# A change to a kernel

A Trainium2 kernel in Tile for eight cores. Each change is traced through the code before it is run; then its result is given, and at the end why.

## The inputs

From the reference program:

~~~python
kernel_name = 'mk_seq_postln_d1_jaxref_r8_14a54f'
~~~

The reference program's inputs, by name, type and shape, before any split over the cores:

~~~text
L0_attn_hidden_states: bfloat16 [2, 512, 512]
L0_attn_Wq: bfloat16 [512, 4096]
L0_attn_Wk: bfloat16 [512, 1024]
L0_attn_Wv: bfloat16 [512, 1024]
L0_attn_Wo: bfloat16 [4096, 512]
L0_ffn_W_base: bfloat16 [512, 512]
L0_ffn_b_base: bfloat16 [512]
L0_ffn_W_router: bfloat16 [8, 512]
L0_ffn_b_router: bfloat16 [8]
L0_ffn_lora_A: bfloat16 [8, 512, 16]
L0_ffn_lora_B: bfloat16 [8, 16, 512]
~~~

## The kernel

This version passes the check below.

~~~python
import contextlib
import itertools
import concourse.bass as bass
import concourse.tile as tile
from concourse import mybir
from concourse.libnrt import PhysicalAddress, get_dma_mask_from_physical, logical_to_physical_core_id
BF = mybir.dt.bfloat16
F32 = mybir.dt.float32
ALU = mybir.AluOpType
ACT = mybir.ActivationFunctionType
AX = mybir.AxisListType
S, C, D = 512, 512, 128
SCALE = D ** -0.5
EPS = 1e-5
HG = ("core_b", "hbm")
ALL = ("core_a", "core_b", "hbm")
def input_shard_spec():
    return {
        "L0_attn_hidden_states": ("core_a", None, None),
        "L0_attn_Wq": (None, HG),
        "L0_attn_Wk": (None, HG),
        "L0_attn_Wv": (None, HG),
        "L0_attn_Wo": (HG, None),
        "L0_ffn_W_base": (ALL, None),
        "L0_ffn_W_router": (ALL, None),
        "L0_ffn_lora_A": (ALL, None, None),
    }
ORDER = """
v.1 v.3 k.0 K.0@A V.1@D C q.0.1 q.0.2 q.0.3 q.0.0 Q.0.1@D V.3@A D Q.0.2@D Q.0.0@A k.1 Q.0.3@D s.2.0.0 K.1@A
s.3.0.2 s.2.0.2 s.1.0.0 l s.0.0.0 c.2.0.0 s.1.0.1 e.2.0.0 c.1.0.0 e.1.0.0 c.2.0.2 c.3.0.2 e.2.0.2 e.3.0.2
c.0.0.0 q.1.0 c.1.0.1 s.2.0.1 q.1.1 s.3.0.1 Q.1.0@A c.3.0.1 e.1.0.1 e.0.0.0 Q.1.1@A s.3.0.3 q.1.2 q.1.3
e.3.0.1 c.2.0.1 s.3.0.0 b Q.1.2@D c.3.0.3 e.2.0.1 m.2.0.2 m.1.0.1 m.0.0.0 v.0 Q.1.3@A e.3.0.3 s.3.1.3 c.3.0.0
s.3.1.1 B@A e.3.0.0 V.0@A L s.3.1.2 c.3.1.3 v.2 s.3.1.0 s.2.1.0 s.2.1.1 m.3.0.3 c.3.1.1 e.3.1.3 V.2@A e.3.1.1
c.3.1.2 s.2.1.2 a.3.0.0 c.3.1.0 c.2.1.2 c.2.1.0 e.3.1.2 e.3.1.0 z.3.0.0 a.3.0.1 m.3.1.3 e.2.1.2 z.3.0.1 g
m.2.1.2 a.2.0.0 c.2.1.1 z.2.0.0 a.2.0.1 e.2.1.0 gr gi.1 n.3.0.1 gl z.2.0.1 n.3.0.0 s.1.1.0 a.3.1.0 n.2.0.1
a.3.1.1 e.2.1.1 a.1.0.0 z.3.1.1 z.3.1.0 n.2.0.0 t.3.0 a.1.0.1 a.2.1.1 z.1.0.0 a.2.1.0 n.3.1.1 n.3.1.0 n.1.0.0
s.0.1.0 z.1.0.1 s.1.1.1 o.3.0@A t.3.1 c.0.1.0 w.3.0 z.2.1.0 o.3.1@A e.0.1.0 c.1.1.1 n.2.1.0 m.0.1.0 a.0.0.1
w.3.1 e.1.1.1 t.2.0 a.0.0.0 c.1.1.0 n.1.0.1 z.2.1.1 e.1.1.0 o.2.0@A n.2.1.1 m.1.1.1 z.0.0.1 z.0.0.0 a.0.1.0
a.0.1.1 a.1.1.0 z.0.1.0 z.0.1.1 n.0.0.1 a.1.1.1 t.1.0 z.1.1.1 z.1.1.0 n.0.1.0 o.1.0@A p.3 gi.2 w.2.0 n.0.0.0
t.2.1 o.2.1@A w.1.0 gi.3 n.1.1.0 n.1.1.1 t.1.1 t.0.0 w.2.1 gi.0 o.1.1@A x.3 n.0.1.1 p.2 o.0.0@D x.2 w.1.1
t.0.1 at.A.0 p.1 ck wc.0.0.1 o.0.1@A wc.0.0.0 wc.0.1.1 xt.A.0@D wc.0.1.0 at.A.1 sq.A.0 x.1 at.A.2 pc.0.1
sq.A.1 xt.A.2@A sq.A.2 pc.0.0 x.0 xt.A.1@D rz.A mq.A rs.A y.A.0 y.A.1 za.A zb.A at.B.0 rq.A dg.A rh.A sq.B.0
xt.B.0@A zc.A fm rz.B zd.A ze.A mq.B ff@D hT.A rh.B gm.A fs res.A hw.A rs.B ep.A lb.A rq.B yt.B ye.B@A za.B
zb.B dg.B b2.A zc.B yb.B a2.A zd.B ze.B hT.B gm.B r2.A nm.A hw.B lb.B b2.B n2.A@A a2.B sh.A ep.B r2.B n2.B
sh.B
""".split()
BANKS = (
    "0123456701234570612345607432604531762041537061243560212650473620615703412567340156"
)
def kernel(tc, ins, outs):
    nc = tc.nc
    x_d = ins["L0_attn_hidden_states"][0]
    out = outs[0]
    PSUM = bass.MemoryType.PSUM
    with (
        tc.tile_pool(name="const", bufs=1) as cp,
        tc.tile_pool(name="pt", bufs=20) as ptp,
        tc.tile_pool(name="work", bufs=2) as wp,
        contextlib.ExitStack() as stack,
    ):
        psum = [stack.enter_context(tc.tile_pool(name=f"ps{k}", bufs=1, space=PSUM)) for k in range(8)]
        turn = itertools.chain((int(k) for k in BANKS), itertools.cycle(range(8)))
        def bank(shape, dt=F32):
            return psum[next(turn)].tile(shape, dt, name="bank")
        def copy(eng, out, in_):
            if eng == "A":
                nc.scalar.copy(out=out, in_=in_)
            else:
                nc.vector.tensor_copy(out=out, in_=in_)
        def ctile(shape, dt, name):
            return cp.tile(shape, dt, name=name)
        ident = ctile([128, 128], BF, "ident")
        nc.gpsimd.memset(ident[:], 1.0)
        nc.gpsimd.affine_select(out=ident[:], in_=ident[:], pattern=[[-1, 128]], compare_op=ALU.is_equal,
                                fill=0.0, base=0, channel_multiplier=1)
        nc.scalar.preload_act_table_set("natural_log_exp_and_others")
        warm = ctile([128, 128], BF, "warm")
        nc.vector.memset(warm[:], 0.0)
        x_sb = ctile([128, 4, C], BF, "x_sb")
        x_r = x_d.rearrange("(t p) c -> p t c", p=128)
        wk = ctile([128, 4, 256], BF, "wk")
        wv = ctile([128, 4, 256], BF, "wv")
        wq = ctile([128, 4, 1024], BF, "wq")
        wq_r = ins["L0_attn_Wq"].rearrange("(t p) n -> p t n", p=128)
        for t in range(4):
            (nc.sync if t % 2 == 0 else nc.scalar).dma_start(out=x_sb[:, t:t + 1, :], in_=x_r[:, t:t + 1, :])
        ld = nc.sync.dma_start
        ld(out=wv[:], in_=ins["L0_attn_Wv"].rearrange("(t p) n -> p t n", p=128))
        ld(out=wk[:], in_=ins["L0_attn_Wk"].rearrange("(t p) n -> p t n", p=128))
        ld(out=wq[:, :, 0:256], in_=wq_r[:, :, 0:256])
        ld(out=wq[:, :, 256:512], in_=wq_r[:, :, 256:512])
        ld(out=wq[:, :, 512:1024], in_=wq_r[:, :, 512:1024])
        wn = ctile([65, C], BF, "wn")
        ld(out=wn[0:64], in_=ins["L0_ffn_W_base"][:, :])
        ld(out=wn[64:65], in_=ins["L0_ffn_W_router"][:, :])
        lA = ctile([128, 4, 16], BF, "lA")
        ld(out=lA[:], in_=ins["L0_ffn_lora_A"].rearrange("e (t p) r -> p (e t) r", p=128))
        wo = ctile([128, 8, C], BF, "wo")
        ld(out=wo[:], in_=ins["L0_attn_Wo"].rearrange("(h p) n -> p h n", p=128))
        lB = ctile([128, C], BF, "lB")
        ld(out=lB[:], in_=ins["L0_ffn_lora_B"].rearrange("e r o -> (e r) o"))
        bb = ctile([128, C], BF, "bb")
        ld(out=bb[:], in_=ins["L0_ffn_b_base"][:].rearrange("(o n) -> o n", o=1).to_broadcast([128, C]))
        br = ctile([128, 8], BF, "br")
        ld(out=br[:], in_=ins["L0_ffn_b_router"][:].rearrange("(o n) -> o n", o=1).to_broadcast([128, 8]))
        pid = nc.partition_id()
        avg = ctile([128, 128], BF, "avg")
        nc.vector.memset(avg[:], 1.0 / C)
        eps = ctile([128, 1], F32, "eps")
        nc.vector.memset(eps[:], EPS)
        sel = ctile([128, 32], BF, "sel")
        nc.gpsimd.memset(sel[:], 0.0)
        for k in range(4):
            nc.gpsimd.affine_select(out=sel[:], in_=sel[:], pattern=[[-64, 2], [-1, 16]],
                                    compare_op=ALU.not_equal, fill=1.0, base=-16 * k, channel_multiplier=1)
        v_sb = ctile([128, 4, 2, 129], BF, "v_sb")
        nc.vector.memset(v_sb[:, :, :, 128:129], 1.0)
        xT = ctile([128, 4, S], BF, "xT")
        kT = ctile([128, 2, S], BF, "kT")
        qT = ctile([128, 2, 4, 4, 128], BF, "qT")
        oT = ctile([128, 8, 4, 128], BF, "oT")
        o_all = ctile([128, 4, 8, 128], BF, "o_all")
        r_all = ctile([128, 4, 8], F32, "r_all")
        pay = ctile([128, 324], BF, "pay")
        fw = ctile([128, 8, 324], BF, "fw")
        wbT = ctile([128, 4, C], BF, "wbT")
        lora = ctile([128, 4, 128], BF, "lora")
        router = ctile([128, 4, 10], BF, "router")
        nc.gpsimd.memset(router[:, :, 8:9], 1.0 / C)
        nc.gpsimd.memset(router[:, :, 9:10], -1.0 / C)
        wmean = ctile([65, 1], F32, "wmean")
        invk = ctile([128, 8], F32, "invk")
        for j in range(8):
            nc.gpsimd.memset(invk[:, j:j + 1], 1.0 / (j + 1))
        zero8 = ctile([128, 8], F32, "zero8")
        nc.gpsimd.memset(zero8[:], 0.0)
        ones_c = ctile([128, 1], BF, "ones_c")
        nc.gpsimd.memset(ones_c[:], 1.0)
        parts = [ctile([128, C], BF, f"part{i}") for i in range(4)]
        recv = [ctile([128, C], BF, f"recv{i}") for i in range(4)]
        phases = {"A": [3, 2, 1], "B": [0]}
        pieces = {f: [(32 * s, 32 * s + 32) for s in range(len(qs))] for f, qs in phases.items()}
        gath_all = ctile([128, 8, C], BF, "gath")
        nc.vector.memset(gath_all[:], 0.0)
        gath, row = {}, 0
        for f in phases:
            gath[f] = [gath_all[row + a:row + b] for a, b in pieces[f]]
            row += 32 * len(phases[f])
        flags = ctile([1, 32], BF, "flags")
        every = ctile([1, 8, 32], BF, "every")
        anybad = ctile([1, 1], mybir.dt.int32, "anybad")
        bad = ctile([128, 32], BF, "bad")
        P = {}
        ET = mybir.EngineType
        def x_trans(t):
            ps = bank([128, 4, 128], BF)
            for c in range(4):
                nc.tensor.transpose(ps[:, c], x_sb[:, t, c * 128:(c + 1) * 128], ident[:])
            copy("DA"[t % 2], xT[:, :, t * 128:(t + 1) * 128], ps[:])
        def v_mm(t):
            ps = P["v", t] = bank([128, 2, 128])
            for c in range(4):
                nc.tensor.matmul(ps[:], lhsT=xT[:, c, t * 128:(t + 1) * 128], rhs=wv[:, c, :], start=c == 0, stop=c == 3)
        def v_copy(t, eng):
            copy(eng, v_sb[:, t, :, 0:128], P["v", t][:])
        def k_mm(g):
            ps = P["k", g] = bank([128, S])
            for c in range(4):
                nc.tensor.matmul(ps[:], lhsT=wk[:, c, g * 128:(g + 1) * 128], rhs=xT[:, c, :], start=c == 0, stop=c == 3)
        def k_copy(g, eng):
            copy(eng, kT[:, g, :], P["k", g][:])
        def q_mm(g, h):
            ps = P["q", g, h] = bank([128, 4, 128])
            hh = g * 4 + h
            for c in range(4):
                nc.tensor.matmul(ps[:], lhsT=wq[:, c, hh * 128:(hh + 1) * 128], rhs=xT[:, c, :], start=c == 0, stop=c == 3)
        def q_copy(g, h, eng):
            copy(eng, qT[:, g, :, h, :], P["q", g, h][:])
        def s_mm(i, g, j):
            ps = P["s", i, g, j] = bank([128, 4, 128])
            nc.tensor.matmul(ps[:], lhsT=kT[:, g, j * 128:(j + 1) * 128], rhs=qT[:, g, i], start=True, stop=True)
        def s_clamp(i, g, j):
            ps = P["s", i, g, j]
            nc.vector.tensor_scalar(out=ps[:], in0=ps[:], scalar1=60.0 / SCALE, scalar2=-85.0 / SCALE, op0=ALU.min, op1=ALU.max)
        def s_exp(i, g, j):
            pt = P["p", i, g, j] = ptp.tile([128, 4, 128], BF, name="pt")
            nc.scalar.activation(out=pt[:], in_=P["s", i, g, j][:], func=ACT.Exp, scale=SCALE)
        def s_mask(i, g, j):
            pt = P["p", i, g, j]
            nc.gpsimd.affine_select(out=pt[:], in_=pt[:], pattern=[[0, 4], [1, 128]], compare_op=ALU.is_ge,
                                    fill=0.0, base=0, channel_multiplier=-1)
        def av_mm(i, g, p):
            av = P["a", i, g, p] = bank([128, 2, 129])
            for h in range(2):
                for j in range(i + 1):
                    nc.tensor.matmul(av[:, h], lhsT=P["p", i, g, j][:, p * 2 + h, :], rhs=v_sb[:, j, g, :], start=j == 0, stop=j == i)
        def av_recip(i, g, p):
            h = g * 4 + p * 2
            nc.vector.reciprocal(out=r_all[:, i, h:h + 2], in_=P["a", i, g, p][:, :, 128])
        def av_norm(i, g, p):
            av, h = P["a", i, g, p], g * 4 + p * 2
            nc.vector.tensor_tensor(out=o_all[:, i, h:h + 2, :], in0=av[:, :, 0:128],
                                    in1=r_all[:, i, h:h + 2].unsqueeze(2).to_broadcast([128, 2, 128]), op=ALU.mult)
        def o_trans(i, g):
            ps = P["t", i, g] = bank([128, 4, 128], BF)
            for h in range(4):
                nc.tensor.transpose(ps[:, h], o_all[:, i, g * 4 + h, :], ident[:])
        def o_copy(i, g, eng):
            copy(eng, oT[:, g * 4:(g + 1) * 4, i, :], P["t", i, g][:])
        def wo_mm(i, half, src=oT):
            if half == 0:
                P["w", i] = bank([128, C])
            for h in range(half * 4, half * 4 + 4):
                nc.tensor.matmul(P["w", i][:], lhsT=src[:, h, i, :], rhs=wo[:, h, :], start=h == 0, stop=h == 7)
        def wo_part(i):
            nc.vector.scalar_tensor_tensor(out=parts[i][:], in0=x_sb[:, i, :], scalar=0.25, in1=P["w", i][:], op0=ALU.mult, op1=ALU.add)
        def wo_mm_cols(i, heads, cols):
            if heads == 0:
                P["w", i, cols] = bank([128, 256])
            for h in range(heads * 4, heads * 4 + 4):
                nc.tensor.matmul(P["w", i, cols][:], lhsT=oT[:, h, i, :], rhs=wo[:, h, cols * 256:(cols + 1) * 256], start=h == 0, stop=h == 7)
        def wo_part_cols(i, cc_):
            cs = slice(cc_ * 256, (cc_ + 1) * 256)
            nc.vector.scalar_tensor_tensor(out=parts[i][:, cs], in0=x_sb[:, i, cs], scalar=0.25, in1=P["w", i, cc_][:], op0=ALU.mult, op1=ALU.add)
        def wo_send(i):
            inc = cc.remote_dma_broadcast_einops(recv[i][:], parts[i][:], remote_sem=cc.sems[i], rearrange="R (S a) f -> S (R a) f")
            cc.wait_inc(cc.sems[i], inc, acquire=[recv[i][:]])
        def w_mean():
            junk = wp.tile([65, C], BF, name="junk")
            nc.scalar.activation(out=junk[:], in_=wn[:], func=ACT.Copy, scale=1.0 / C, accum_out=wmean[:])
        def w_center():
            nc.vector.tensor_scalar(out=wn[:], in0=wn[:], scalar1=wmean[:], scalar2=None, op0=ALU.subtract)
        def w_trans():
            P["b"] = bank([128, 4, 66], BF)
            for c in range(4):
                nc.tensor.transpose(P["b"][:, c, 0:65], wn[:, c * 128:(c + 1) * 128], ident[0:65, 0:65])
        def w_copy(eng):
            copy(eng, pay[:, 0:260].rearrange("p (c o) -> p c o", c=4), P["b"][:, :, 0:65])
        def lora_mean():
            P["l"] = bank([128, 16])
            for c in range(4):
                nc.tensor.matmul(P["l"][:], lhsT=avg[:], rhs=lA[:, c], start=c == 0, stop=c == 3)
        def lora_center():
            nc.vector.tensor_tensor(out=pay[:, 260:324].rearrange("p (t r) -> p t r", t=4), in0=lA[:],
                                    in1=P["l"][:].unsqueeze(1).to_broadcast([128, 4, 16]), op=ALU.subtract)
        def w_send():
            inc = cc.remote_dma_broadcast_einops(fw[:], pay[:], remote_sem=cc.sems[9], repeat="R p f -> S p R f")
            cc.wait_inc(cc.sems[9], inc, acquire=[fw[:]])
        def lora_unpack():
            nc.gpsimd.tensor_copy(out=lora[:].rearrange("p c (e r) -> p e c r", e=8),
                                  in_=fw[:, :, 260:324].rearrange("p e (c r) -> p e c r", c=4))
        def router_unpack():
            nc.gpsimd.tensor_copy(out=router[:, :, 0:8].rearrange("p c e -> p e c"),
                                  in_=fw[:, :, 0:260].rearrange("p e (c o) -> p e c o", c=4)[:, :, :, 64])
        def w_resid(c):
            nc.gpsimd.tensor_copy(out=wbT[:, c, :].rearrange("p (e o) -> p e o", e=8), in_=fw[:, :, c * 65:c * 65 + 64])
            blk = wbT[:, c, c * 128:(c + 1) * 128]
            nc.gpsimd.tensor_tensor(out=blk, in0=blk, in1=ident[:], op=ALU.add)
        class Ffn:
            def __init__(self, f, qs, gath, sem):
                self.f, self.qs, self.gath, self.sem = f, qs, gath, sem
                self.T = 32 * len(qs)
            def at_mm(self, s):
                if s == 0:
                    self.pt = bank([128, 4, 128])
                for c in range(4):
                    nc.tensor.matmul(self.pt[:, c, s * 32:s * 32 + 32], lhsT=recv[self.qs[s]][:, c * 128:(c + 1) * 128],
                                     rhs=sel[:], start=True, stop=True)
            def xt_copy(self, s, eng):
                if s == 0:
                    self.xt = wp.tile([128, 4, 128], BF, name="xt")
                cs = slice(s * 32, s * 32 + 32)
                copy(eng, self.xt[:, :, cs], self.pt[:, :, cs])
            def square(self, s):
                if s == 0:
                    self.x2 = wp.tile([128, 4, 128], BF, name="x2")
                cs = slice(s * 32, s * 32 + 32)
                nc.scalar.activation(out=self.x2[:, :, cs], in_=self.pt[:, :, cs], func=ACT.Square)
            def mean_sq(self):
                T, pz = self.T, self.pz
                self.r3 = wp.tile([128, 6], F32, name="r3")
                self.mq = mq = wp.tile([128, 2], F32, name="mq")
                nc.vector.scalar_tensor_tensor(out=mq[:T, 1:2], in0=pz[:T, 8:9], scalar=pz[:T, 9:10], in1=eps[:T], op0=ALU.mult, op1=ALU.add)
            def rstd(self):
                T, r3 = self.T, self.r3
                nc.scalar.activation(out=r3[:T, 3:4], in_=self.pz[:T, 10:11], func=ACT.Ln, bias=self.mq[:T, 1:2])
                nc.scalar.activation(out=r3[:T, 1:2], in_=r3[:T, 3:4], func=ACT.Exp, scale=-0.5)
            def std(self):
                T, r3 = self.T, self.r3
                nc.scalar.activation(out=r3[:T, 2:3], in_=r3[:T, 3:4], func=ACT.Exp, scale=0.5)
            def eps2(self):
                T, r3 = self.T, self.r3
                self.ep = wp.tile([128, 1], F32, name="ep")
                nc.gpsimd.tensor_scalar(out=self.ep[:T], in0=r3[:T, 2:3], scalar1=r3[:T, 2:3], scalar2=EPS, op0=ALU.mult, op1=ALU.mult)
            def diag(self):
                T = self.T
                self.dg = dg = wp.tile([128, 128], BF, name="dg")
                nc.gpsimd.tensor_scalar(out=dg[:T, :T], in0=ident[:T, :T], scalar1=self.r3[:T, 2:3], scalar2=None, op0=ALU.mult)
            def rz_mm(self):
                T = self.T
                self.pz = pz = bank([128, 11])
                for c in range(4):
                    nc.tensor.matmul(pz[:T, 0:10], lhsT=self.xt[:, c, 0:T], rhs=router[:, c], start=c == 0, stop=c == 3)
                for c in range(4):
                    nc.tensor.matmul(pz[:T, 10:11], lhsT=self.x2[:, c, 0:T], rhs=router[:, c, 8:9], start=c == 0, stop=c == 3)
            def rh_mm(self):
                self.ph = ph = bank([128, 128])
                for c in range(4):
                    nc.tensor.matmul(ph[:, 0:self.T], lhsT=lora[:, c], rhs=self.xt[:, c, 0:self.T], start=c == 0, stop=c == 3)
            def h_copy(self):
                self.hT = wp.tile([128, 128], F32, name="hT")
                nc.scalar.copy(out=self.hT[:, 0:self.T], in_=self.ph[:, 0:self.T])
            def logits(self):
                T = self.T
                self.z = wp.tile([128, 8], F32, name="z")
                nc.vector.scalar_tensor_tensor(out=self.z[:T], in0=self.pz[:T, 0:8], scalar=self.r3[:T, 1:2], in1=br[:T], op0=ALU.mult, op1=ALU.add)
            def sort(self):
                self.zs = wp.tile([128, 8], F32, name="zs")
                nc.vector.max(out=self.zs[:self.T], in_=self.z[:self.T])
            def scan(self):
                T = self.T
                self.cum = wp.tile([128, 8], F32, name="cum")
                nc.vector.tensor_tensor_scan(out=self.cum[:T], data0=self.zs[:T], data1=zero8[:T], initial=-1.0, op0=ALU.add, op1=ALU.add)
            def thresh(self):
                T = self.T
                self.tau = wp.tile([128, 1], F32, name="tau")
                tj = wp.tile([128, 8], F32, name="tj")
                nc.vector.tensor_tensor_reduce(out=tj[:T], in0=self.cum[:T], in1=invk[:T], scale=1.0, scalar=-3.0e38,
                                               op0=ALU.mult, op1=ALU.max, accum_out=self.tau[:T])
            def weights(self):
                T = self.T
                self.we = we = wp.tile([128, 8, 16], BF, name="we")
                nc.vector.tensor_scalar(out=we[:T], in0=self.z[:T].unsqueeze(2).to_broadcast([T, 8, 16]), scalar1=self.tau[:T], scalar2=0.0,
                                        op0=ALU.subtract, op1=ALU.max)
            def y_mm(self, half):
                if half == 0:
                    self.py = bank([128, C])
                for c in range(half * 2, half * 2 + 2):
                    nc.tensor.matmul(self.py[:self.T], lhsT=self.xt[:, c, 0:self.T], rhs=wbT[:, c, :], start=c == 0, stop=False)
            def yt_mm(self):
                T = self.T
                self.pyt = bank([128, 4, 128])
                for m in range(4):
                    for c in range(4):
                        nc.tensor.matmul(self.pyt[:, m, 0:T], lhsT=wbT[:, c, m * 128:(m + 1) * 128], rhs=self.xt[:, c, 0:T], start=c == 0, stop=c == 3)
            def yt_copy(self, eng):
                self.yt = wp.tile([128, 4, 128], BF, name="yt")
                copy(eng, self.yt[:, :, 0:self.T], self.pyt[:, :, 0:self.T])
            def yb_mm(self):
                T = self.T
                self.py = bank([128, C])
                nc.tensor.matmul(self.py[:T], lhsT=self.dg[:T, :T], rhs=bb[:T], start=True, stop=False)
                for m in range(4):
                    nc.tensor.matmul(self.py[:T, m * 128:(m + 1) * 128], lhsT=self.yt[:, m, 0:T], rhs=ident[:], start=False, stop=False)
            def bias_mm(self):
                T = self.T
                nc.tensor.matmul(self.py[:T], lhsT=self.dg[:T, :T], rhs=bb[:T], start=False, stop=False)
            def gate_mm(self):
                T = self.T
                self.pw = bank([128, 128])
                nc.tensor.matmul(self.pw[:, 0:T], lhsT=self.we[:T].rearrange("p e r -> p (e r)"), rhs=ident[:T, :T], start=True, stop=True)
            def gate(self):
                T = self.T
                self.hw = wp.tile([128, 128], BF, name="hw")
                nc.vector.tensor_tensor(out=self.hw[:, 0:T], in0=self.hT[:, 0:T], in1=self.pw[:, 0:T], op=ALU.mult)
            def lora_mm(self):
                nc.tensor.matmul(self.py[:self.T], lhsT=self.hw[:, 0:self.T], rhs=lB[:], start=False, stop=True)
            def stats2(self, eng="D"):
                T, py = self.T, self.py
                self.eng2 = eng
                if eng == "D":
                    self.st2 = wp.tile([128, 6], F32, name="st2")
                    nc.vector.bn_stats(out=self.st2[:T], in_=py[:T])
                else:
                    self.mv2 = mv = wp.tile([128, 2], F32, name="mv2")
                    junk = wp.tile([128, C], BF, name="junk2")
                    nc.scalar.activation(out=junk[:T], in_=py[:T], func=ACT.Copy, scale=-1.0 / C, accum_out=mv[:T, 0:1])
                    nc.scalar.activation(out=junk[:T], in_=py[:T], func=ACT.Square, bias=mv[:T, 0:1], accum_out=mv[:T, 1:2])
            def aggr2(self):
                T = self.T
                self.mv2 = wp.tile([128, 2], F32, name="mv2")
                nc.vector.bn_aggr(out=self.mv2[:T], in_=self.st2[:T])
            def rstd2(self):
                T = self.T
                self.rs = rs = wp.tile([128, 2], F32, name="rs")
                nc.scalar.activation(out=rs[:T, 0:1], in_=self.mv2[:T, 1:2], func=ACT.Ln, bias=self.ep[:T],
                                     scale=1.0 if self.eng2 == "D" else 1.0 / C)
                nc.scalar.activation(out=rs[:T, 0:1], in_=rs[:T, 0:1], func=ACT.Exp, scale=-0.5)
            def shift2(self):
                T, rs = self.T, self.rs
                if self.eng2 == "D":
                    nc.gpsimd.tensor_scalar(out=rs[:T, 1:2], in0=self.mv2[:T, 0:1], scalar1=rs[:T, 0:1], scalar2=-1.0, op0=ALU.mult, op1=ALU.mult)
                else:
                    nc.scalar.activation(out=rs[:T, 1:2], in_=self.mv2[:T, 0:1], func=ACT.Copy, scale=rs[:T, 0:1])
            def norm2(self, eng="D"):
                T, mv, rs, py = self.T, self.mv2, self.rs, self.py
                self.yo = yo = wp.tile([128, C], BF, name="yo")
                if eng == "D":
                    nc.vector.tensor_scalar(out=yo[:T], in0=py[:T], scalar1=mv[:T, 0:1], scalar2=rs[:T, 0:1], op0=ALU.subtract, op1=ALU.mult)
                else:
                    nc.scalar.activation(out=yo[:T], in_=py[:T], func=ACT.Identity, scale=rs[:T, 0:1], bias=rs[:T, 1:2])
            def share(self):
                for arm in tc.SwitchCoreId([ET.Pool], n=256):
                    rank, node = arm.logical % 8, arm.node_id_4
                    phys = [logical_to_physical_core_id(arm.logical - rank + r, node) for r in range(8)]
                    masks = [get_dma_mask_from_physical(p, phys[0]) for p in phys]
                    root = PhysicalAddress.from_phys(phys[0], node_id=node)
                    for k, (a, b) in enumerate(pieces[self.f]):
                        cc.remote_dma(self.gath[k][:, rank, :], self.yo[a:b], remote_sem=cc.sems[self.sem + k], pid=root.pnc,
                                      routing_id=root.rid, dma_engine_mask=masks[rank])
                    if rank == 0:
                        for k, g in enumerate(self.gath):
                            cc.wait_inc(cc.sems[self.sem + k], sum(bin(m).count("1") for m in masks), acquire=[g])
            def share_all(self):
                T, gath, yo = self.T, self.gath[0], self.yo
                inc = cc.remote_dma_broadcast_einops(gath, yo[:T], remote_sem=cc.sems[self.sem], repeat="R p f -> S p R f")
                cc.wait_inc(cc.sems[self.sem], inc, acquire=[gath])
            def put(self, store):
                for k, (lo, hi) in enumerate(pieces[self.f]):
                    for s in range(lo // 32, hi // 32):
                        qi, p0 = self.qs[s], s * 32 - lo
                        for b in range(2):
                            store[b].dma_start(out=out[b, qi * 128:(qi + 1) * 128, :].rearrange("(r a) f -> a r f", r=8),
                                               in_=self.gath[k][p0 + b * 16:p0 + b * 16 + 16])
        def check_sums():
            rr = r_all[:].rearrange("p a b -> p (a b)")
            lim = ctile([128, 32], F32, "lim")
            nc.vector.tensor_scalar(out=lim[:], in0=rr, scalar1=1e-20, scalar2=1e20, op0=ALU.max, op1=ALU.min)
            nc.vector.tensor_tensor(out=bad[:], in0=lim[:], in1=rr, op=ALU.not_equal)
        def flag_mm():
            P["f"] = bank([1, 32])
            nc.tensor.matmul(P["f"][:], lhsT=ones_c[:], rhs=bad[:], start=True, stop=True)
        def flag_copy(eng):
            copy(eng, flags[:], P["f"][:])
        def flag_send():
            inc = cc.remote_dma_broadcast_einops(every[:], flags[:], remote_sem=cc.sems[8], repeat="R p f -> S p R f")
            cc.wait_inc(cc.sems[8], inc, acquire=[every[:]])
        sem0 = dict(zip(phases, (4, 4 + len(phases["A"]))))
        ffn = {f: Ffn(f, qs, gath[f], sem0[f]) for f, qs in phases.items()}
        steps = {
            "v": v_mm, "V": v_copy, "k": k_mm, "K": k_copy, "q": q_mm, "Q": q_copy,
            "s": s_mm, "c": s_clamp, "e": s_exp, "m": s_mask, "a": av_mm, "z": av_recip, "n": av_norm, "t": o_trans, "o": o_copy,
            "w": wo_mm, "p": wo_part, "wc": wo_mm_cols, "pc": wo_part_cols, "x": wo_send,
            "C": w_mean, "D": w_center, "b": w_trans, "B": w_copy, "l": lora_mean, "L": lora_center, "g": w_send, "gl": lora_unpack, "gr": router_unpack, "gi": w_resid,
            "ck": check_sums, "fm": flag_mm, "ff": flag_copy, "fs": flag_send,
        }
        for name, method in {"at": "at_mm", "xt": "xt_copy", "sq": "square", "mq": "mean_sq", "rs": "rstd", "rq": "std", "ep": "eps2",
                             "dg": "diag", "rz": "rz_mm", "rh": "rh_mm", "hT": "h_copy", "za": "logits", "zb": "sort", "zc": "scan",
                             "zd": "thresh", "ze": "weights", "y": "y_mm", "yt": "yt_mm", "ye": "yt_copy", "yb": "yb_mm", "res": "bias_mm",
                             "gm": "gate_mm", "hw": "gate", "lb": "lora_mm", "b2": "stats2", "a2": "aggr2", "r2": "rstd2", "nm": "shift2",
                             "n2": "norm2", "sh": "share"}.items():
            steps[name] = lambda f, *a, method=method: getattr(ffn[f], method)(*a)
        def step(token):
            token, _, eng = token.partition("@")
            name, *args = token.split(".")
            steps[name](*(int(a) if a.isdigit() else a for a in args), *([eng] if eng else []))
        with (
            tc.collective(replica_groups=[list(range(8))], shared_outs=[*(r[:] for r in recv), gath_all[:], every[:], fw[:]],
                          sems=10) as cc,
            tc.manual_schedule(engines={ET.PE, ET.Activation, ET.DVE, ET.Pool, ET.SP}),
        ):
            wps = bank([128, 128])
            for n in range(18):
                nc.tensor.matmul(wps[:], lhsT=warm[:], rhs=warm[:], start=True, stop=True)
            for t in range(4):
                x_trans(t)
            for token in ORDER:
                step(token)
            nc.vector.tensor_reduce(out=anybad[:], in_=every[:], axis=AX.XY, op=ALU.max)
        with tc.If(pid == 0, preferred_fallthrough_block=True):
            for token in ORDER:
                if token[:2] == "sh":
                    ffn[token[3]].put((nc.sync, nc.scalar))
        flag = nc.values_load(anybad[0:1, 0:1], skip_runtime_bounds_check_because="only compared with 0")
        with tc.If(flag > 0, preferred_fallthrough_block=False):
            mask = ctile([128, 4, S], F32, "mask")
            nc.gpsimd.memset(mask[:], 0.0)
            nc.gpsimd.affine_select(out=mask[:], in_=mask[:], pattern=[[128, 4], [-1, S]], compare_op=ALU.is_ge,
                                    fill=-3.0e38, base=0, channel_multiplier=1)
            oT2 = ctile([128, 4, 8, 128], BF, "oT2")
            with tc.For_i(0, 4, 1) as i:
                for hh in range(8):
                    g, h = hh // 4, hh % 4
                    ps = bank([128, S])
                    nc.tensor.matmul(ps[:], lhsT=qT[:, g, bass.ds(i, 1), h, :], rhs=kT[:, g, :], start=True, stop=True)
                    sc = wp.tile([128, S], F32, name="sc")
                    nc.vector.tensor_tensor(out=sc[:], in0=ps[:], in1=mask[:, bass.ds(i, 1), :], op=ALU.add)
                    m = wp.tile([128, 4], F32, name="m")
                    nc.vector.reduce_max(out=m[:, 0:1], in_=sc[:], axis=AX.X)
                    nc.vector.tensor_scalar_mul(m[:, 1:2], m[:, 0:1], -SCALE)
                    p = wp.tile([128, S], BF, name="p")
                    nc.scalar.activation(out=p[:], in_=sc[:], func=ACT.Exp, scale=SCALE, bias=m[:, 1:2], accum_out=m[:, 2:3])
                    nc.vector.reciprocal(out=m[:, 3:4], in_=m[:, 2:3])
                    pp = bank([128, 4, 128], BF)
                    for j in range(4):
                        nc.tensor.transpose(pp[:, j], p[:, j * 128:(j + 1) * 128], ident[:])
                    pT = ptp.tile([128, 4, 128], BF, name="pt")
                    nc.scalar.copy(out=pT[:], in_=pp[:])
                    av = bank([128, 128])
                    for j in range(4):
                        nc.tensor.matmul(av[:], lhsT=pT[:, j], rhs=v_sb[:, j, g, 0:128], start=j == 0, stop=j == 3)
                    o = wp.tile([128, 128], BF, name="o_fb")
                    nc.vector.tensor_scalar_mul(o[:], av[:], m[:, 3:4])
                    po = bank([128, 128], BF)
                    nc.tensor.transpose(po[:], o[:], ident[:])
                    nc.vector.tensor_copy(out=oT2[:, bass.ds(i, 1), hh, :], in_=po[:])
            gath2 = ctile([128, 8, C], BF, "gath2")
            pieces["F"] = [(0, 128)]
            with tc.collective(replica_groups=[list(range(8))], shared_outs=[*(r[:] for r in recv), gath2[:]], sems=5) as cc:
                ffn["F"] = Ffn("F", [3, 2, 1, 0], [gath2[:]], 4)
                for i in range(4):
                    for half in range(2):
                        wo_mm(i, half, oT2[:].rearrange("p i h q -> p h i q"))
                    wo_part(i)
                    wo_send(i)
                for token in ("at.F.0 at.F.1 at.F.2 at.F.3 xt.F.0@A xt.F.1@A xt.F.2@A xt.F.3@A sq.F.0 sq.F.1 sq.F.2 sq.F.3 rz.F mq.F rs.F rq.F ep.F dg.F rh.F hT.F za.F zb.F zc.F zd.F ze.F "
                              "y.F.0 y.F.1 res.F gm.F hw.F lb.F b2.F a2.F r2.F n2.F").split():
                    step(token)
                ffn["F"].share_all()
                ffn["F"].put((nc.gpsimd, nc.gpsimd))
~~~

## The check

Each version is built for the chip and then run in the instruction-level simulator with its race detector on. The run must end, and the outputs must be finite and agree with the reference within bounds. A version can fail by a data race, a semaphore race, a deadlock, NaN or inf, wrong values, a read of memory that it has not written, or a refusal by the build. The simulator fills memory that was never written with NaN and refuses most reads of bytes that still belong to an earlier tile. Tile gives a tile its slot at its first write; tiles of one tag take their slots in the order in which the code first writes them, while other ready work may be reordered; a deadlock over slots is found when the kernel is built.

## Change 1, to the kernel above

~~~diff
--- before.py
+++ after.py
@@ -26,26 +26,26 @@
         "L0_ffn_lora_A": (ALL, None, None),
     }
 ORDER = """
-v.1 v.3 k.0 K.0@A V.1@D C q.0.1 q.0.2 q.0.3 q.0.0 Q.0.1@D V.3@A D Q.0.2@D Q.0.0@A k.1 Q.0.3@D s.2.0.0 K.1@A
-s.3.0.2 s.2.0.2 s.1.0.0 l s.0.0.0 c.2.0.0 s.1.0.1 e.2.0.0 c.1.0.0 e.1.0.0 c.2.0.2 c.3.0.2 e.2.0.2 e.3.0.2
-c.0.0.0 q.1.0 c.1.0.1 s.2.0.1 q.1.1 s.3.0.1 Q.1.0@A c.3.0.1 e.1.0.1 e.0.0.0 Q.1.1@A s.3.0.3 q.1.2 q.1.3
-e.3.0.1 c.2.0.1 s.3.0.0 b Q.1.2@D c.3.0.3 e.2.0.1 m.2.0.2 m.1.0.1 m.0.0.0 v.0 Q.1.3@A e.3.0.3 s.3.1.3 c.3.0.0
-s.3.1.1 B@A e.3.0.0 V.0@A L s.3.1.2 c.3.1.3 v.2 s.3.1.0 s.2.1.0 s.2.1.1 m.3.0.3 c.3.1.1 e.3.1.3 V.2@A e.3.1.1
-c.3.1.2 s.2.1.2 a.3.0.0 c.3.1.0 c.2.1.2 c.2.1.0 e.3.1.2 e.3.1.0 z.3.0.0 a.3.0.1 m.3.1.3 e.2.1.2 z.3.0.1 g
-m.2.1.2 a.2.0.0 c.2.1.1 z.2.0.0 a.2.0.1 e.2.1.0 gr gi.1 n.3.0.1 gl z.2.0.1 n.3.0.0 s.1.1.0 a.3.1.0 n.2.0.1
-a.3.1.1 e.2.1.1 a.1.0.0 z.3.1.1 z.3.1.0 n.2.0.0 t.3.0 a.1.0.1 a.2.1.1 z.1.0.0 a.2.1.0 n.3.1.1 n.3.1.0 n.1.0.0
-s.0.1.0 z.1.0.1 s.1.1.1 o.3.0@A t.3.1 c.0.1.0 w.3.0 z.2.1.0 o.3.1@A e.0.1.0 c.1.1.1 n.2.1.0 m.0.1.0 a.0.0.1
-w.3.1 e.1.1.1 t.2.0 a.0.0.0 c.1.1.0 n.1.0.1 z.2.1.1 e.1.1.0 o.2.0@A n.2.1.1 m.1.1.1 z.0.0.1 z.0.0.0 a.0.1.0
-a.0.1.1 a.1.1.0 z.0.1.0 z.0.1.1 n.0.0.1 a.1.1.1 t.1.0 z.1.1.1 z.1.1.0 n.0.1.0 o.1.0@A p.3 gi.2 w.2.0 n.0.0.0
-t.2.1 o.2.1@A w.1.0 gi.3 n.1.1.0 n.1.1.1 t.1.1 t.0.0 w.2.1 gi.0 o.1.1@A x.3 n.0.1.1 p.2 o.0.0@D x.2 w.1.1
-t.0.1 at.A.0 p.1 ck wc.0.0.1 o.0.1@A wc.0.0.0 wc.0.1.1 xt.A.0@D wc.0.1.0 at.A.1 sq.A.0 x.1 at.A.2 pc.0.1
-sq.A.1 xt.A.2@A sq.A.2 pc.0.0 x.0 xt.A.1@D rz.A mq.A rs.A y.A.0 y.A.1 za.A zb.A at.B.0 rq.A dg.A rh.A sq.B.0
-xt.B.0@A zc.A fm rz.B zd.A ze.A mq.B ff@D hT.A rh.B gm.A fs res.A hw.A rs.B ep.A lb.A rq.B yt.B ye.B@A za.B
-zb.B dg.B b2.A zc.B yb.B a2.A zd.B ze.B hT.B gm.B r2.A nm.A hw.B lb.B b2.B n2.A@A a2.B sh.A ep.B r2.B n2.B
-sh.B
+v.2 v.1 k.0 q.0.1 q.0.3 Q.0.1@A V.1@A C K.0@D Q.0.3@D V.2@A q.0.2 q.0.0 Q.0.0@D D Q.0.2@A q.1.3 s.1.0.1 bm.0
+s.1.0.0 s.3.0.3 s.2.0.2 Q.1.3@A s.0.0.0 c.1.0.1 c.3.0.3 e.1.0.1 c.1.0.0 e.3.0.3 c.0.0.0 c.2.0.2 s.2.0.0
+s.3.0.0 e.1.0.0 q.1.1 k.1 s.3.0.1 c.2.0.0 s.2.0.1 c.3.0.0 m.1.0.1 e.0.0.0 c.3.0.1 bm.1 e.2.0.0 K.1@A q.1.0
+c.2.0.1 Q.1.0@D e.2.0.2 m.0.0.0 m.3.0.3 q.1.2 Q.1.1@A s.3.0.2 l e.3.0.0 v.0 Q.1.2@A c.3.0.2 e.3.0.1 L V.0@A
+e.3.0.2 s.3.1.2 s.1.1.1 c.3.1.2 m.2.0.2 b a.1.0.1 a.1.0.0 s.3.1.0 e.2.0.1 c.1.1.1 z.1.0.0 v.3 e.3.1.2 s.0.1.0
+s.1.1.0 B@A c.3.1.0 a.2.0.1 n.1.0.0 V.3@A a.0.0.0 a.2.0.0 z.1.0.1 e.3.1.0 e.1.1.1 c.1.1.0 z.2.0.1 e.1.1.0
+a.3.0.1 n.1.0.1 z.2.0.0 s.3.1.3 n.2.0.1 g t.1.0 s.3.1.1 n.2.0.0 z.0.0.0 c.3.1.3 z.3.0.1 c.3.1.1 o.1.0@A
+a.3.0.0 s.2.1.1 e.3.1.3 e.3.1.1 n.0.0.0 w.1.0 m.1.1.1 gl m.3.1.3 t.2.0 z.3.0.0 om c.2.1.1 a.1.1.0 o.2.0@A
+e.2.1.1 a.3.1.1 gi.3 n.3.0.0 c.0.1.0 s.2.1.0 e.0.1.0 a.3.1.0 s.2.1.2 n.3.0.1 t.3.0 z.1.1.0 c.2.1.0 c.2.1.2
+o.3.0@D gi.0 w.2.0 m.0.1.0 e.2.1.0 a.1.1.1 a.0.0.1 bc.1@D z.3.1.0 e.2.1.2 m.2.1.2 w.3.0 z.3.1.1 n.3.1.0
+n.3.1.1 t.3.1 n.1.1.0 z.1.1.1 z.0.0.1 bc.0@D o.3.1@A a.0.1.1 n.1.1.1 a.2.1.0 a.2.1.1 z.2.1.0 n.0.0.1 z.2.1.1
+t.1.1 w.3.1 o.1.1@A n.2.1.1 n.2.1.0 z.0.1.1 p.3 gi.1 t.0.0 a.0.1.0 z.0.1.0 t.2.1 o.2.1@D w.1.1 o.0.0@A n.0.1.0
+n.0.1.1 x.3 w.2.1 ck t.0.1 at.A.0 gi.2 p.1 x.1 p.2 wc.0.0.1 wc.0.0.0 xt.A.0@D sq.A.0 o.0.1@A wc.0.1.0 wc.0.1.1
+pc.0.0 x.2 at.A.2 pc.0.1 xt.A.2@A gr at.A.1 sq.A.1 x.0 xt.A.1@D sq.A.2 wu.0 rz.A mq.A y.A.0 fm rh.A rs.A za.A
+hT.A at.B.0 rq.A y.A.1 dg.A zb.A sq.B.0 zc.A zd.A ff@D xt.B.0@A ze.A rz.B ep.A gm.A mq.B rh.B res.A rs.B hw.A
+fs rq.B hT.B lb.A za.B yt.B zb.B zc.B zd.B ep.B b2.A ye.B@D ze.B dg.B wu.1 gm.B yb.B r2.A hw.B n2.A@A lb.B
+b2.B r2.B n2.B@A n2.A@D sh.A n2.B@D sh.B
 """.split()
 BANKS = (
-    "0123456701234570612345607432604531762041537061243560212650473620615703412567340156"
+    "01234567012347061523476052714532614705271436521637523140241357234237143250601734527163"
 )
 def kernel(tc, ins, outs):
     nc = tc.nc
@@ -121,14 +121,16 @@
         oT = ctile([128, 8, 4, 128], BF, "oT")
         o_all = ctile([128, 4, 8, 128], BF, "o_all")
         r_all = ctile([128, 4, 8], F32, "r_all")
-        pay = ctile([128, 324], BF, "pay")
-        fw = ctile([128, 8, 324], BF, "fw")
+        pay = ctile([128, 328], BF, "pay")
+        fw = ctile([128, 8, 328], BF, "fw")
+        omean = ctile([128, 4], F32, "omean")
         wbT = ctile([128, 4, C], BF, "wbT")
         lora = ctile([128, 4, 128], BF, "lora")
         router = ctile([128, 4, 10], BF, "router")
         nc.gpsimd.memset(router[:, :, 8:9], 1.0 / C)
         nc.gpsimd.memset(router[:, :, 9:10], -1.0 / C)
         wmean = ctile([65, 1], F32, "wmean")
+        bmean = ctile([128, 2], F32, "bmean")
         invk = ctile([128, 8], F32, "invk")
         for j in range(8):
             nc.gpsimd.memset(invk[:, j:j + 1], 1.0 / (j + 1))
@@ -237,12 +239,15 @@
         def w_copy(eng):
             copy(eng, pay[:, 0:260].rearrange("p (c o) -> p c o", c=4), P["b"][:, :, 0:65])
         def lora_mean():
-            P["l"] = bank([128, 16])
-            for c in range(4):
-                nc.tensor.matmul(P["l"][:], lhsT=avg[:], rhs=lA[:, c], start=c == 0, stop=c == 3)
+            P["l"] = bank([128, 20])
+            for c in range(4):
+                nc.tensor.matmul(P["l"][:, 0:16], lhsT=avg[:], rhs=lA[:, c], start=c == 0, stop=c == 3)
+            for c in range(4):
+                nc.tensor.matmul(P["l"][:, 16 + c:17 + c], lhsT=wn[0:64, c * 128:(c + 1) * 128], rhs=avg[0:64, 0:1], start=True, stop=True)
         def lora_center():
             nc.vector.tensor_tensor(out=pay[:, 260:324].rearrange("p (t r) -> p t r", t=4), in0=lA[:],
-                                    in1=P["l"][:].unsqueeze(1).to_broadcast([128, 4, 16]), op=ALU.subtract)
+                                    in1=P["l"][:, 0:16].unsqueeze(1).to_broadcast([128, 4, 16]), op=ALU.subtract)
+            nc.vector.tensor_scalar(out=pay[:, 324:328], in0=P["l"][:, 16:20], scalar1=1.0 / (8 * C), scalar2=None, op0=ALU.add)
         def w_send():
             inc = cc.remote_dma_broadcast_einops(fw[:], pay[:], remote_sem=cc.sems[9], repeat="R p f -> S p R f")
             cc.wait_inc(cc.sems[9], inc, acquire=[fw[:]])
@@ -252,30 +257,47 @@
         def router_unpack():
             nc.gpsimd.tensor_copy(out=router[:, :, 0:8].rearrange("p c e -> p e c"),
                                   in_=fw[:, :, 0:260].rearrange("p e (c o) -> p e c o", c=4)[:, :, :, 64])
+        def out_mean():
+            nc.vector.tensor_reduce(out=omean[:], in_=fw[:, :, 324:328].rearrange("p e c -> p c e"), axis=AX.X, op=ALU.add)
         def w_resid(c):
-            nc.gpsimd.tensor_copy(out=wbT[:, c, :].rearrange("p (e o) -> p e o", e=8), in_=fw[:, :, c * 65:c * 65 + 64])
+            nc.gpsimd.tensor_scalar(out=wbT[:, c, :].rearrange("p (e o) -> p e o", e=8), in0=fw[:, :, c * 65:c * 65 + 64],
+                                    scalar1=omean[:, c:c + 1], scalar2=None, op0=ALU.subtract)
             blk = wbT[:, c, c * 128:(c + 1) * 128]
             nc.gpsimd.tensor_tensor(out=blk, in0=blk, in1=ident[:], op=ALU.add)
+        def row_mean(k):
+            junk = wp.tile([128, C], BF, name="junk3")
+            nc.scalar.activation(out=junk[:], in_=(lB, bb)[k][:], func=ACT.Copy, scale=-1.0 / C, accum_out=bmean[:, k:k + 1])
+        def row_center(k, eng):
+            t = (lB, bb)[k]
+            if eng == "D":
+                nc.vector.tensor_scalar(out=t[:], in0=t[:], scalar1=bmean[:, k:k + 1], scalar2=None, op0=ALU.add)
+            else:
+                nc.scalar.activation(out=t[:], in_=t[:], func=ACT.Identity, bias=bmean[:, k:k + 1])
+        def keep_warm(k):
+            wps = bank([128, 512])
+            for n in range(2):
+                nc.tensor.matmul(wps[:], lhsT=ident[:], rhs=wo[:, n, :], start=True, stop=True)
         class Ffn:
             def __init__(self, f, qs, gath, sem):
                 self.f, self.qs, self.gath, self.sem = f, qs, gath, sem
                 self.T = 32 * len(qs)
+                self.pt = {}
+                self.yo = ctile([128, C], BF, f"yo{f}")
             def at_mm(self, s):
-                if s == 0:
-                    self.pt = bank([128, 4, 128])
+                self.pt[s] = bank([128, 4, 32])
                 for c in range(4):
-                    nc.tensor.matmul(self.pt[:, c, s * 32:s * 32 + 32], lhsT=recv[self.qs[s]][:, c * 128:(c + 1) * 128],
+                    nc.tensor.matmul(self.pt[s][:, c], lhsT=recv[self.qs[s]][:, c * 128:(c + 1) * 128],
                                      rhs=sel[:], start=True, stop=True)
             def xt_copy(self, s, eng):
                 if s == 0:
                     self.xt = wp.tile([128, 4, 128], BF, name="xt")
                 cs = slice(s * 32, s * 32 + 32)
-                copy(eng, self.xt[:, :, cs], self.pt[:, :, cs])
+                copy(eng, self.xt[:, :, cs], self.pt[s][:])
             def square(self, s):
                 if s == 0:
                     self.x2 = wp.tile([128, 4, 128], BF, name="x2")
                 cs = slice(s * 32, s * 32 + 32)
-                nc.scalar.activation(out=self.x2[:, :, cs], in_=self.pt[:, :, cs], func=ACT.Square)
+                nc.scalar.activation(out=self.x2[:, :, cs], in_=self.pt[s][:], func=ACT.Square)
             def mean_sq(self):
                 T, pz = self.T, self.pz
                 self.r3 = wp.tile([128, 6], F32, name="r3")
@@ -365,40 +387,22 @@
                 nc.vector.tensor_tensor(out=self.hw[:, 0:T], in0=self.hT[:, 0:T], in1=self.pw[:, 0:T], op=ALU.mult)
             def lora_mm(self):
                 nc.tensor.matmul(self.py[:self.T], lhsT=self.hw[:, 0:self.T], rhs=lB[:], start=False, stop=True)
-            def stats2(self, eng="D"):
+            def square2(self):
                 T, py = self.T, self.py
-                self.eng2 = eng
+                self.v2 = wp.tile([128, 1], F32, name="v2")
+                junk = wp.tile([128, C], BF, name="junk2")
+                nc.scalar.activation(out=junk[:T], in_=py[:T], func=ACT.Square, accum_out=self.v2[:T])
+            def rstd2(self):
+                T = self.T
+                self.rs = rs = wp.tile([128, 2], F32, name="rs")
+                nc.scalar.activation(out=rs[:T, 0:1], in_=self.v2[:T], func=ACT.Ln, bias=self.ep[:T], scale=1.0 / C)
+                nc.scalar.activation(out=rs[:T, 1:2], in_=rs[:T, 0:1], func=ACT.Exp, scale=-0.5)
+            def norm2(self, eng):
+                T, rs, py = self.T, self.rs, self.py
                 if eng == "D":
-                    self.st2 = wp.tile([128, 6], F32, name="st2")
-                    nc.vector.bn_stats(out=self.st2[:T], in_=py[:T])
+                    nc.vector.tensor_scalar(out=self.yo[:T, 0:224], in0=py[:T, 0:224], scalar1=rs[:T, 1:2], scalar2=None, op0=ALU.mult)
                 else:
-                    self.mv2 = mv = wp.tile([128, 2], F32, name="mv2")
-                    junk = wp.tile([128, C], BF, name="junk2")
-                    nc.scalar.activation(out=junk[:T], in_=py[:T], func=ACT.Copy, scale=-1.0 / C, accum_out=mv[:T, 0:1])
-                    nc.scalar.activation(out=junk[:T], in_=py[:T], func=ACT.Square, bias=mv[:T, 0:1], accum_out=mv[:T, 1:2])
-            def aggr2(self):
-                T = self.T
-                self.mv2 = wp.tile([128, 2], F32, name="mv2")
-                nc.vector.bn_aggr(out=self.mv2[:T], in_=self.st2[:T])
-            def rstd2(self):
-                T = self.T
-                self.rs = rs = wp.tile([128, 2], F32, name="rs")
-                nc.scalar.activation(out=rs[:T, 0:1], in_=self.mv2[:T, 1:2], func=ACT.Ln, bias=self.ep[:T],
-                                     scale=1.0 if self.eng2 == "D" else 1.0 / C)
-                nc.scalar.activation(out=rs[:T, 0:1], in_=rs[:T, 0:1], func=ACT.Exp, scale=-0.5)
-            def shift2(self):
-                T, rs = self.T, self.rs
-                if self.eng2 == "D":
-                    nc.gpsimd.tensor_scalar(out=rs[:T, 1:2], in0=self.mv2[:T, 0:1], scalar1=rs[:T, 0:1], scalar2=-1.0, op0=ALU.mult, op1=ALU.mult)
-                else:
-                    nc.scalar.activation(out=rs[:T, 1:2], in_=self.mv2[:T, 0:1], func=ACT.Copy, scale=rs[:T, 0:1])
-            def norm2(self, eng="D"):
-                T, mv, rs, py = self.T, self.mv2, self.rs, self.py
-                self.yo = yo = wp.tile([128, C], BF, name="yo")
-                if eng == "D":
-                    nc.vector.tensor_scalar(out=yo[:T], in0=py[:T], scalar1=mv[:T, 0:1], scalar2=rs[:T, 0:1], op0=ALU.subtract, op1=ALU.mult)
-                else:
-                    nc.scalar.activation(out=yo[:T], in_=py[:T], func=ACT.Identity, scale=rs[:T, 0:1], bias=rs[:T, 1:2])
+                    nc.scalar.activation(out=self.yo[:T, 224:512], in_=py[:T, 224:512], func=ACT.Copy, scale=rs[:T, 1:2])
             def share(self):
                 for arm in tc.SwitchCoreId([ET.Pool], n=256):
                     rank, node = arm.logical % 8, arm.node_id_4
@@ -441,14 +445,13 @@
             "v": v_mm, "V": v_copy, "k": k_mm, "K": k_copy, "q": q_mm, "Q": q_copy,
             "s": s_mm, "c": s_clamp, "e": s_exp, "m": s_mask, "a": av_mm, "z": av_recip, "n": av_norm, "t": o_trans, "o": o_copy,
             "w": wo_mm, "p": wo_part, "wc": wo_mm_cols, "pc": wo_part_cols, "x": wo_send,
-            "C": w_mean, "D": w_center, "b": w_trans, "B": w_copy, "l": lora_mean, "L": lora_center, "g": w_send, "gl": lora_unpack, "gr": router_unpack, "gi": w_resid,
+            "C": w_mean, "D": w_center, "b": w_trans, "B": w_copy, "l": lora_mean, "L": lora_center, "g": w_send, "gl": lora_unpack, "gr": router_unpack, "gi": w_resid, "om": out_mean, "bm": row_mean, "bc": row_center, "wu": keep_warm,
             "ck": check_sums, "fm": flag_mm, "ff": flag_copy, "fs": flag_send,
         }
         for name, method in {"at": "at_mm", "xt": "xt_copy", "sq": "square", "mq": "mean_sq", "rs": "rstd", "rq": "std", "ep": "eps2",
                              "dg": "diag", "rz": "rz_mm", "rh": "rh_mm", "hT": "h_copy", "za": "logits", "zb": "sort", "zc": "scan",
                              "zd": "thresh", "ze": "weights", "y": "y_mm", "yt": "yt_mm", "ye": "yt_copy", "yb": "yb_mm", "res": "bias_mm",
-                             "gm": "gate_mm", "hw": "gate", "lb": "lora_mm", "b2": "stats2", "a2": "aggr2", "r2": "rstd2", "nm": "shift2",
-                             "n2": "norm2", "sh": "share"}.items():
+                             "gm": "gate_mm", "hw": "gate", "lb": "lora_mm", "b2": "square2", "r2": "rstd2", "n2": "norm2", "sh": "share"}.items():
             steps[name] = lambda f, *a, method=method: getattr(ffn[f], method)(*a)
         def step(token):
             token, _, eng = token.partition("@")
@@ -514,7 +517,7 @@
                     wo_part(i)
                     wo_send(i)
                 for token in ("at.F.0 at.F.1 at.F.2 at.F.3 xt.F.0@A xt.F.1@A xt.F.2@A xt.F.3@A sq.F.0 sq.F.1 sq.F.2 sq.F.3 rz.F mq.F rs.F rq.F ep.F dg.F rh.F hT.F za.F zb.F zc.F zd.F ze.F "
-                              "y.F.0 y.F.1 res.F gm.F hw.F lb.F b2.F a2.F r2.F n2.F").split():
+                              "y.F.0 y.F.1 res.F gm.F hw.F lb.F b2.F r2.F n2.F@D n2.F@A").split():
                     step(token)
                 ffn["F"].share_all()
                 ffn["F"].put((nc.gpsimd, nc.gpsimd))
~~~

### Trace

1. The hunks, in order.
 - `ORDER` is rewritten. New tokens are `bm`, `bc`, `om` and `wu`; `a2` and `nm` are gone, and `n2` comes in two halves.
 - `BANKS` grows from 82 to 86 digits.
 - `pay` and `fw` widen from 324 to 328 columns; `omean` [128,4] and `bmean` [128,2] are new.
 - `lora_mean` writes 20 PSUM columns and reads `wn[0:64]`; `lora_center` also writes `pay[:, 324:328]`.
 - `out_mean`, `row_mean`, `row_center` and `keep_warm` are new; `w_resid` subtracts `omean`.
 - `Ffn` has one bank per piece in `pt`, and a const tile `yo{f}`.
 - `square2`, `rstd2` and `norm2` replace the bn_stats path.
 - The step table and the fallback token list follow.

2. Does `BANKS` match the number of `bank()` calls? Warm-up takes 0 and the four `x_trans` take 1-4. Then v.2=5, v.1=6, k.0=7, q.0.1=0, q.0.3=1, q.0.2=2, q.0.0=3, q.1.3=4, s.1.0.1=7, s.1.0.0=0, s.3.0.3=6, s.2.0.2=1, s.0.0.0=5. At the end: wu.0=0, rz.A=6, y.A.0=0, fm=1, rh.A=7, at.B.0=3, rz.B=4, gm.A=5, rh.B=2, yt.B=7, wu.1=1, gm.B=6, yb.B=3. The last digit falls on the last call, so string and program agree at 86.

3. Can a bank be wanted while its old tile still has a reader later in the order? That could be a slot deadlock, since each pool has `bufs=1`.
 - Early: s.1.0.1 takes 7 after `K.0@D`; k.1 takes 7 after `e.1.0.1`; s.3.0.1 takes 6 after `e.3.0.3`; s.2.0.1 takes 0 after `e.1.0.0`; q.1.0 takes 5 after `e.0.0.0`; `l` takes 1 after `e.2.0.2`; v.0 takes 4 after `Q.1.1@A`.
 - Middle: s.3.1.2=5 follows `Q.1.0@D`; s.1.1.1=3 follows `e.3.0.0`; b=2 follows `Q.1.2@A`; a.1.0.1=6 follows `e.3.0.1`; a.1.0.0=1 follows `L`; s.0.1.0=0 follows `e.2.0.1`; a.0.0.0=7 follows `V.3@A`; a.2.0.0=1 follows `n.1.0.0`; t.1.0=6 follows `n.1.0.1`; w.1.0=6 follows `o.1.0@A`; a.1.1.0=7 follows `n.0.0.0`; w.2.0=0 follows `e.0.1.0`; w.3.0=1 follows `e.2.1.2`.
 - Late: a.0.1.1=5 follows `n.3.1.1`; a.0.1.0=2 follows `n.2.1.1`; t.0.1=7 follows `n.2.1.0`; at.A.0=1 follows `p.3`; wc.0.0.1=4 follows `o.0.0@A`; wc.0.0.0=3 follows `o.2.1@D`; at.A.2=2 follows `n.0.1.0`; at.A.1=5 follows `n.0.1.1`; wu.0=0 follows `p.2`; rz.A=6 follows `p.1`; fm=1 follows `sq.A.0`; rz.B=4 follows `pc.0.1`; yb.B=3 follows `xt.B.0@A`; gm.B=6 follows `za.A`.
 Every reuse comes after the last reader in written order, so no cycle forms.

4. Does the new order read anything before its producer? `s.1.0.1` needs all four `Q.0.h` and K.0; `Q.0.2@A` is the last, before it. `s.3.1.2` needs K.1 and `Q.1.2@A`, both earlier. `a.3.0.1` needs `V.3@A` and `m.3.0.3`, both earlier. `a.2.1.0` needs `m.2.1.2`, which precedes it. `t.0.0` follows `n.0.0.1`, `w.2.1` follows `o.2.1@D`, and `wc.0.1.0` follows `o.0.1@A`. `ck` follows the last reciprocal, `z.0.1.0`. The 20 `pt` tiles of the main path fit `bufs=20`.

5. Is the widened payload fully written? `w_copy` writes 0:260, `lora_center` 260:324 and 324:328. `B@A` and `L` precede `g`. `fw` is [128,8,328], and the broadcast "R p f -> S p R f" takes its sizes from the tiles. The slices at `c * 65` and 260:324 still index inside one row.

6. Do the four new matmuls spoil the lora sum in the same bank? Each has `start=True` and clears the bits of the whole bank. The Trainium skill's PSUM page says only bits are cleared, and unwritten bytes keep their data. The group in columns 0:16 has ended at c=3 and is only read afterwards, so it survives. Operands: lhsT `wn[0:64, 128 cols]` and rhs `avg[0:64, 0:1]`, both on partitions 0-63, M=128, N=1. `D` centres `wn` before `l`.

7. Is `omean` the right number? Each rank gives the sum of its 64 centred outputs divided by 512, plus 1/(8·512). Summing eight ranks gives the mean of W over all outputs plus 1/512. The identity added by `blk + ident` has output mean 1/512, so `wbT` has zero output mean. The reduction writes F32, and bf16 rounding in `pay` is relative to values near 1/4096, which is negligible.

8. Who orders `om` on VectorE after the remote writes? `cc.wait_inc(cc.sems[9], inc, acquire=[fw[:]])` comes in `g`, well before `om`; `every` and `recv` are likewise acquired and then read by other engines. All `gi` tokens follow `om`. Everything that the send of `g` waits for, `B` and `L` included, comes before `om` in the order, so a stall of VectorE at `om` cannot hold back the send it awaits.

9. Are the rows of `lB` and `bb` centred before use? `bm.k` writes minus the mean into its own column through `accum_out`; `bc.1@D` and `bc.0@D` add it in place. `res.A`, `yb.B` and both `lb` come later. The stall of ScalarE at `bm.0` is on an independent load and ends.

10. Is the second norm still right without a mean? The terms in `py` are `xt·wbT`, `dg·bb` and `hw·lB`; steps 7 and 9 make each one zero-mean over outputs up to rounding. So `Square` with `accum_out`, then Ln(v2/C + ep) and Exp(-0.5), is the inverse deviation. `ep.A` and `ep.B` precede their `r2`.

11. Do the two `norm2` halves collide? ScalarE reads `py[:T, 224:512]` and VectorE `py[:T, 0:224]` of one bank. The Trainium skill's PSUM page counts even read against read as a collision, but the bank-level dependency tracking serializes two engines on one bank. The halves cover 0:512 of `yo`, and each `sh` follows both. ACT Copy with an SBUF pointer scale fits the ScalarE page's statement that scale may be a [128,1] pointer operand.

12. Pieces and fallback. `xt_copy` and `square` read `self.pt[s]`, written by `at.A.s` from `recv[3]`, `recv[2]`, `recv[1]`; x.3, x.1 and x.2 come before their at. tokens. `keep_warm` reads the loaded `wo` and `ident`; its unread tile in bank 0 is followed by a TensorE write, which is queue order. In the fallback, 32 traced calls leave the cycle at 0: w takes 0-3, at 4-7, rz 0, rh 1, y 2, gm 3, all freed in time. `norm2` gets its required `eng` from `n2.F@D n2.F@A`. SBUF growth is a few KiB.

13. Weighing: no slot cycle, no unwritten read and no algebraic slip was found. The riskiest new access is VectorE reading `fw` in `out_mean`, closed by the acquire in `w_send`. What remains is rounding from dropping the exact mean, and the builder's view of the Copy scale. The forecast is a pass.

Verdict before the run: it passes the check (chance of passing: 89 in 100).

### Result

The version passed the check.

## Why change 1 passed

A near version was refused by the build:

~~~text
AssertionError: custom_op TENSOR_TENSOR_REDUCE: in0 and in1 are both PSUM; copy one to SBUF first
~~~

From that version to this one (the hunks that bear on the fault; 3 others are left out):

~~~diff
--- before.py
+++ after.py
@@ -388,23 +388,13 @@
             def lora_mm(self):
                 nc.tensor.matmul(self.py[:self.T], lhsT=self.hw[:, 0:self.T], rhs=lB[:], start=False, stop=True)
-            def squares2(self, eng):
+            def square2(self):
                 T, py = self.T, self.py
-                if eng == "D":
-                    self.s2 = wp.tile([128, 1], F32, name="s2")
-                    junk = wp.tile([128, 256], BF, name="junk2d")
-                    nc.vector.tensor_tensor_reduce(out=junk[:T], in0=py[:T, 0:256], in1=py[:T, 0:256], scale=1.0, scalar=0.0,
-                                                   op0=ALU.mult, op1=ALU.add, accum_out=self.s2[:T])
-                else:
-                    self.s2a = wp.tile([128, 1], F32, name="s2a")
-                    junk = wp.tile([128, 256], BF, name="junk2a")
-                    nc.scalar.activation(out=junk[:T], in_=py[:T, 256:512], func=ACT.Square, accum_out=self.s2a[:T])
-            def var2(self):
-                T = self.T
                 self.v2 = wp.tile([128, 1], F32, name="v2")
-                nc.vector.tensor_scalar(out=self.v2[:T], in0=self.s2[:T], scalar1=1.0 / C, scalar2=self.ep[:T], op0=ALU.mult, op1=ALU.add)
+                junk = wp.tile([128, C], BF, name="junk2")
+                nc.scalar.activation(out=junk[:T], in_=py[:T], func=ACT.Square, accum_out=self.v2[:T])
             def rstd2(self):
                 T = self.T
                 self.rs = rs = wp.tile([128, 2], F32, name="rs")
-                nc.scalar.activation(out=rs[:T, 0:1], in_=self.s2a[:T], func=ACT.Ln, bias=self.v2[:T], scale=1.0 / C)
+                nc.scalar.activation(out=rs[:T, 0:1], in_=self.v2[:T], func=ACT.Ln, bias=self.ep[:T], scale=1.0 / C)
                 nc.scalar.activation(out=rs[:T, 1:2], in_=rs[:T, 0:1], func=ACT.Exp, scale=-0.5)
             def norm2(self, eng):
~~~

The sum of squares for the second norm is where the near version of this rewrite was refused. In `square2` the matmul result `py`, a PSUM tile, is squared by `nc.scalar.activation(... func=ACT.Square, accum_out=self.v2[:T])`. That instruction names `py` once, so it has a single PSUM tensor input.

The near version split the work. Its VectorE half called `tensor_tensor_reduce` with `in0=py[:T, 0:256], in1=py[:T, 0:256]`. The message refuses exactly that: "in0 and in1 are both PSUM; copy one to SBUF first". The PSUM page of the Trainium skill gives the same rule: a VectorE instruction may take at most one tensor input from PSUM, and given two the chip reads the second as zeros without an error. The build stopped the near version; it was not run.

The other VectorE operations with two tensor inputs that touch PSUM keep to the rule. `lora_center` pairs `lA` in SBUF with `P["l"]`, and `gate` pairs `hT` in SBUF with `pw`. The VectorE half of `norm2` reads `py` with only a pointer scalar beside it, which the page does not count.

Dropping the mean is sound because `omean` and `row_center` make all three terms of `py` zero-mean over the outputs, up to rounding.

The trace in hindsight. The forecast was right. Steps 3, 7, 9 and 10 decided it: no bank cycle, and all three terms of `py` centred. The 86 digits, the listed banks, the 20 `pt` tiles and the 32 fallback calls recount correctly. 

The trace never asked how many PSUM tensors each VectorE instruction takes, which is the rule the near version broke; step 10 only names `Square` with `accum_out`. Step 7's "values near 1/4096" is a guess, since the weights are not printed. The pass settles, for the simulator, step 13's two doubts: rounding from the dropped mean and the `Copy` scale operand.

To carry over. When a reduction over a matmul result moves between ScalarE and VectorE, count the tensor inputs that lie in PSUM: a VectorE instruction may take one, even when both operands would be the same slice.
